# A change to a kernel

A Trainium2 kernel in raw Bass. Each change is traced through the code before it is run; then its result is given, and at the end why.

## The inputs

From the reference program:

~~~python
kernel_name = 'mk_adaln_d1_jaxref_r4_a360af'
_drawn_inputs = setup_inputs
def setup_inputs(seed: int=0):
    np.random.seed(seed)
    _w = jnp.asarray
    def _L0_attn_setup():
        import jax, jax.numpy as jnp
        import numpy as np
        EPS = 1e-15
        HEAD_DIM = 32
        PAD_VAL = 1.0
        key = jax.random.key(seed)
        k1, k2, k3, k4 = jax.random.split(key, 4)
        B, N, C = (2, 1024, 512)
        s = 1.0 / np.sqrt(C).astype(np.float32)
        x = jax.random.normal(k1, (B, N, C), jnp.float32)
        w_qkv = jax.random.normal(k2, (3 * C, C), jnp.float32) * s
        w_proj = jax.random.normal(k3, (C, C), jnp.float32) * s
        b_proj = jax.random.normal(k4, (C,), jnp.float32) * 0.01
        return {'x': x, 'w_qkv': w_qkv, 'w_proj': w_proj, 'b_proj': b_proj}
    _L0_attn_in = _L0_attn_setup()
    def _L0_ffn_setup():
        import jax, jax.numpy as jnp
        import numpy as np
        E = 8
        K = 2
        DIM = 512
        INTER = 352
        N_SHARED = 2
        STD = 0.02
        key = jax.random.key(seed)
        ks = jax.random.split(key, 9)
        B, S = (2, 512)
        return {'x': jax.random.normal(ks[0], (B, S, DIM), dtype=jnp.float32), 'gate_w': jax.random.normal(ks[1], (E, DIM), dtype=jnp.float32) * STD, 'router_bias': jnp.zeros((E,), dtype=jnp.float32), 'W1': jax.random.normal(ks[2], (E, DIM, INTER), dtype=jnp.float32) * STD, 'W3': jax.random.normal(ks[3], (E, DIM, INTER), dtype=jnp.float32) * STD, 'W2': jax.random.normal(ks[4], (E, INTER, DIM), dtype=jnp.float32) * STD, 'sw1': jax.random.normal(ks[5], (N_SHARED * INTER, DIM), dtype=jnp.float32) * STD, 'sw3': jax.random.normal(ks[6], (N_SHARED * INTER, DIM), dtype=jnp.float32) * STD, 'sw2': jax.random.normal(ks[7], (DIM, N_SHARED * INTER), dtype=jnp.float32) * STD}
    _L0_ffn_in = _L0_ffn_setup()
    _L0_c = _w((lambda *s: np.random.randn(*s).astype(np.float32) * 0.05)(4, 512))
    _L0_wmod = _w((lambda *s: np.random.randn(*s).astype(np.float32) * 0.05)(512, 6 * 512) * 512 ** (-0.5))
    _d = {'L0_attn_x': _L0_attn_in['x'], 'L0_attn_w_qkv': _L0_attn_in['w_qkv'], 'L0_attn_w_proj': _L0_attn_in['w_proj'], 'L0_attn_b_proj': _L0_attn_in['b_proj'], 'L0_ffn_gate_w': _L0_ffn_in['gate_w'], 'L0_ffn_router_bias': _L0_ffn_in['router_bias'], 'L0_ffn_W1': _L0_ffn_in['W1'], 'L0_ffn_W3': _L0_ffn_in['W3'], 'L0_ffn_W2': _L0_ffn_in['W2'], 'L0_ffn_sw1': _L0_ffn_in['sw1'], 'L0_ffn_sw3': _L0_ffn_in['sw3'], 'L0_ffn_sw2': _L0_ffn_in['sw2'], 'L0_c': _L0_c, 'L0_wmod': _L0_wmod}
    _x0 = _d['L0_attn_x']
    _d['L0_attn_x'] = jax.random.normal(jax.random.fold_in(jax.random.key(seed), 1), (4, 1024, 512), dtype=_x0.dtype)
    del _x0
    return _d
def setup_inputs(seed=0):
    import zlib
    import numpy as np
    out = dict(_drawn_inputs(seed))
    spreads = {'L0_ffn_router_bias': (0.0, 0.8)}
    factors = {'L0_attn_w_qkv': 5.444,
     'L0_attn_w_proj': 5.11,
     'L0_attn_b_proj': 8.0,
     'L0_ffn_gate_w': 8.0,
     'L0_ffn_W1': 7.974,
     'L0_ffn_W3': 7.808,
     'L0_ffn_W2': 7.806,
     'L0_ffn_sw1': 4.003,
     'L0_ffn_sw3': 3.918,
     'L0_ffn_sw2': 3.91,
     'L0_c': 2.848,
     'L0_wmod': 2.84}
    for name, (base, spread) in spreads.items():
        noise = np.random.default_rng([zlib.crc32(name.encode()), seed]).standard_normal(out[name].shape)
        drawn = base * np.exp(spread * noise) if base else spread * noise
        out[name] = jnp.asarray(drawn.astype(out[name].dtype))
    for name, factor in factors.items():
        out[name] = (out[name] * factor).astype(out[name].dtype)
    return out
~~~

## The kernel

This version passes the check below. Parts that the changes do not touch are left out, as marked.

~~~python
from contextlib import ExitStack
import concourse.bass as bass
from concourse import mybir
F32 = mybir.dt.float32
F16 = mybir.dt.float16
I32 = mybir.dt.int32
U32 = mybir.dt.uint32
ALU = mybir.AluOpType
ACT = mybir.ActivationFunctionType
AX = mybir.AxisListType
P = 128
B, N, C = 4, 1024, 512
HEAD = 32
T = B * N
TILES = T // P
BT = N // P
KC = C // P
E, TOP = 8, 2
INTER = 352
SHARED = 704
SH_TILES = 6
SH_HALF = SHARED - 5 * P
SLOT_TILES = (T * TOP + E * (P - 1)) // P
SLOTS = SLOT_TILES * P
SCALE = 64.0
VK_SCALE = 1.0 / SCALE ** 3
GRP = 4
VKW = P + 4
IT = 3
LN_EPS, DEN_EPS, SUM_EPS = 1e-5, 1e-15, 1e-12
SA, CA = range(2)
GAB, SB, CB = range(3)
UP_COLS = KC * 2 * SHARED
SH_COLS = UP_COLS + SH_TILES * C
PIECE = SH_COLS // TILES
LAG = BT
TAIL = LAG + 3
STEPS_PER_SLOT = 2
TAIL_STEPS = STEPS_PER_SLOT * TAIL
CHUNKS = TILES // 2
EARLY = 8
EARLY_STEPS = SH_TILES * EARLY
X_RING, QT_RING, HT_RING, XR_RING, X2_RING, H2T_RING, STAGE_RING, W_RING, Y_RING, YB = 4, 9, 3, 2, 3, 3, 6, 4, 4, 8
WP = 2 * KC + 3
W13_COLS = KC * 2 * 2 * INTER
W_COLS = W13_COLS + IT * 2 * C
CONSTS = 5
PAIRS = TOP * TILES
PAIR_RING = 8
PAIRS_PER_STEP = 6
PAIRS_FROM = TAIL_STEPS + 4
PICKED = 4
BIG = 1e30
LIST_STEP = PAIRS_FROM + (PAIRS + PAIRS_PER_STEP - 1) // PAIRS_PER_STEP
GB_LOADS = 16 * (3 + B)
MODS = 6
class Parts:
    pass
def at_least(eng, sem, count):
    if count > 0:
        eng.wait_ge(sem, count)
def ring_use(i, ring):
    return 16 * (i // ring + 1)
def ring_uses(total, j, ring):
    return 16 * len(range(j, total, ring))
def split_matmul(nc, out, lhs, rhs, first, last):
    (lh, ll), (rh, rl) = lhs, rhs
    nc.tensor.matmul(out, lh, rh, start=first, stop=False, skip_group_check=True)
    nc.tensor.matmul(out, lh, rl, start=False, stop=False, skip_group_check=True)
    return nc.tensor.matmul(out, ll, rh, start=False, stop=last, skip_group_check=True)
def rows_of(dram, i):
    return dram[i * P:(i + 1) * P, :]
def tile(i):
    return 0 <= i < TILES
def w_piece(m, p):
    e, q = p // WP, p % WP
    if q < 2 * KC:
        k, which = q // 2, q % 2
        return (m.w1_d, m.w3_d)[which][e, k * P:(k + 1) * P, :], m.w13[:, e, k, :, which * INTER:(which + 1) * INTER], P, INTER
    k = q - 2 * KC
    rows = min(P, INTER - k * P)
    return m.w2_d[e, k * P:k * P + rows, :], m.w2[0:rows, e, k, :, :], rows, C
def w_turn(q):
    if q < TAIL_STEPS:
        return range(q, q + 1)
    left, steps, i = E * WP - TAIL_STEPS, EARLY_STEPS - TAIL_STEPS, q - TAIL_STEPS
    return range(TAIL_STEPS + left * i // steps, TAIL_STEPS + left * (i + 1) // steps)
def down_due(q):
    return q >= SH_TILES and q % SH_TILES == (1 if q < TAIL_STEPS else 2) and q // SH_TILES != EARLY
def pair_turn(q):
    first = PAIRS_PER_STEP * (q - PAIRS_FROM)
    return range(min(max(first, 0), PAIRS), min(max(first + PAIRS_PER_STEP, 0), PAIRS))
def step_width(j):
    return P if j < SH_TILES - 1 else SH_HALF
def early_turn(q):
    c, j = q // SH_TILES - EARLY, q % SH_TILES
    late, total = CHUNKS - EARLY, 2 * EARLY
    first, last = total * c // late, total * (c + 1) // late
    at = first + {1: 0, 3: 1, 4: 2, 5: 3}.get(j, last)
    return at if at < last else None
def combine_order():
    out = []
    for n in range(EARLY, CHUNKS):
        turns = [early_turn(q) for q in range(SH_TILES * n, SH_TILES * (n + 1))]
        out += [t for t in turns if t is not None] + [2 * n, 2 * n + 1]
    return out
def sync_program(nc, m, sp):
    def load_x(i):
        if tile(i):
            at_least(sp, m.cen_done, i - X_RING + 1)
            sp.dma_start(m.xb[:, i % X_RING, :], rows_of(m.x, i)).then_inc(m.x_loaded[i % X_RING], 16)
    def load_sh(i):
        if tile(i):
            at_least(sp, m.s_lo, i - 1)
            sp.dma_start(m.sstage[:, i % 2, :], m.sh_flat[:, i * PIECE:(i + 1) * PIECE]).then_inc(m.s_loaded[i % 2], 16)
    def turn_h(i):
        if tile(i):
            sp.wait_ge(m.h_lo, i + 1)
            at_least(sp, m.q_done, i - HT_RING + 1)
            sp.dma_start_transpose(m.ht[:, i % HT_RING, :, :], m.hl[:, i % 2, :, :].rearrange("p s n -> p (s n)")).then_inc(m.ht_loaded[i % HT_RING], 16)
    def turn_o(t):
        if tile(t):
            sp.wait_ge(m.o_lo, t + 1)
            at_least(sp, m.y_done, t - 1)
            sp.dma_start_transpose(m.ot[:, t % 2, :, :], m.ol[:, t % 2, :, :].rearrange("p s n -> p (s n)")).then_inc(m.ot_loaded[t % 2], 16)
    def turn_h2(t):
        if tile(t):
            sp.wait_ge(m.h2_lo, t + 1)
            at_least(sp, m.l_done, t - H2T_RING + 1)
            if t >= H2T_RING:
                sp.wait_ge(m.h2t_stored[t % H2T_RING], ring_use(t - H2T_RING, H2T_RING))
            rows = m.hl2[:, t % 2, :, :].rearrange("p s n -> p (s n)")
            sp.dma_start_transpose(m.h2t[:, t % H2T_RING, :, :], rows).then_inc(m.h2t_loaded[t % H2T_RING], 16)
            sp.dma_start(rows_of(m.h2_d, t), rows).then_inc(m.hl2_stored[t % 2], 16)
    def load_xr(t):
        if tile(t):
            at_least(sp, m.xg_done, t - XR_RING + 1)
            sp.dma_start(m.xr[:, t % XR_RING, :], rows_of(m.x, t)).then_inc(m.xr_loaded[t % XR_RING], 16)
    def store_x2(t):
        if tile(t):
            sp.wait_ge(m.x2_done, t + 1)
            sp.dma_start(rows_of(m.x2_d, t), m.x2[:, t % X2_RING, :]).then_inc(m.x2_stored[t % X2_RING], 16)
    def store_h2t(t):
        if tile(t):
            sp.wait_ge(m.h2t_loaded[t % H2T_RING], ring_use(t, H2T_RING))
            sp.dma_start(m.h2t_d[t], m.h2t[:, t % H2T_RING, :, :].rearrange("p j n -> p (j n)")).then_inc(m.h2t_stored[t % H2T_RING], 16)
    def load_rows_f(b):
        at_least(sp, m.h_done, 8 * b - 8)
        for r, src in ((SA, m.mod_d[b, 0:C]), (CA, m.mod_d[b, C:2 * C])):
            sp.dma_start(m.rows_f[:, b % 2, r, :], src.partition_broadcast(P)).then_inc(m.rows_f_loaded[b % 2], 16)
    def load_rows_b(b):
        at_least(sp, m.h2_done, 8 * b - 8)
        at_least(sp, m.wp_mul, KC * b)
        sp.dma_start(m.rows_ga[:, :], m.mod_d[b, 2 * C:3 * C].partition_broadcast(P)).then_inc(m.rows_b_loaded[b % 2], 16)
        for r, src in ((GAB, m.gab_d[b, :]), (SB, m.mod_d[b, 3 * C:4 * C]), (CB, m.mod_d[b, 4 * C:5 * C])):
            sp.dma_start(m.rows_b[:, b % 2, r, :], src.partition_broadcast(P)).then_inc(m.rows_b_loaded[b % 2], 16)
    def load_wp(b, k):
        p = KC * b + k
        at_least(sp, m.wp_lo, p - 1)
        sp.dma_start(m.wp_raw[:, p % 2, :], m.wproj_t[k * P:(k + 1) * P, :]).then_inc(m.wp_loaded[p % 2], 16)
    def load_h(n):
        if n >= CHUNKS:
            return
        at_least(sp, m.up_done, SH_TILES * (n - 1))
        for u in range(2):
            t = 2 * n + u
            sp.wait_ge(m.h2t_stored[t % H2T_RING], ring_use(t, H2T_RING))
            sp.dma_start(m.s_ht[:, n % 2, u, :, :].rearrange("p j n -> p (j n)"), m.h2t_d[t]).then_inc(m.s_ht_loaded[n % 2], 16)
    def load_xs(n):
        for u in range(2):
            t = 2 * n + u
            at_least(sp, m.s_xs_stored[u], 16 * n)
            sp.wait_ge(m.x2_stored[t % X2_RING], ring_use(t, X2_RING))
            sp.dma_start(m.s_xs[:, u, :], rows_of(m.x2_d, t)).then_inc(m.s_xs_loaded[u], 16)
    def store_xs(n):
        for u in range(2):
            sp.wait_ge(m.s_xs_done, 2 * n + u + 1)
            sp.dma_start(rows_of(m.x2s_d if n < EARLY else m.out, 2 * n + u), m.s_xs[:, u, :]).then_inc(m.s_xs_stored[u], 16)
    def shared_step(q):
        n, j = q // SH_TILES, q % SH_TILES
        if j == 1:
            load_h(n + 1)
        if j == 4 and n >= 1:
            store_xs(n - 1)
            load_xs(n)
# ... lines 186 to 193 left out
    for s in range(-3, TILES + TAIL):
# ... lines 195 to 228 left out
        if s == TILES - 1:
            sp.wait_ge(m.ht_loaded[(TILES - 1) % HT_RING], ring_use(TILES - 1, HT_RING))
            load_h(0)
        if s == TILES:
# ... lines 233 to 244 left out
    def turn_g(t):
        if t < SLOT_TILES:
            sp.wait_ge(m.gathered[t % 2], ring_use(t, 2))
            at_least(sp, m.h3_done, t - 1)
            sp.dma_start_transpose(m.xt[:, t % 2, :, :], m.g[:, t % 2, :]).then_inc(m.xt_loaded[t % 2], 16)
    def store_y(t):
        sp.wait_ge(m.ey_ready, t + 1)
        sp.dma_start(rows_of(m.y_d, t), m.y[:, t % 2, :]).then_inc(m.y_stored[t % 2], 16)
    turn_g(0)
    turn_g(1)
# ... lines 255 to 264 left out
    def load_xc(r):
        if r < 2 * EARLY:
            at_least(sp, m.out_stored[r % Y_RING], 16 * (r // Y_RING))
            sp.dma_start(m.xc[:, r % Y_RING, :], rows_of(m.x2s_d, r)).then_inc(m.xc_loaded[r % Y_RING], 16)
    def store_out(r):
        sp.wait_ge(m.c_added, r + 1)
        sp.dma_start(rows_of(m.out, r), m.xc[:, r % Y_RING, :]).then_inc(m.out_stored[r % Y_RING], 16)
    for b in range(B):
        sp.dma_start(m.gb4[:, b, :], m.mod_d[b, 5 * C:6 * C].partition_broadcast(P)).then_inc(m.s_gb_loaded, 16)
# ... lines 274 to 289 left out
    for j in range(Y_RING):
        sp.wait_ge(m.out_stored[j], ring_uses(2 * EARLY, j, Y_RING))
def gpsimd_program(nc, m, pool):
    order = combine_order()
    steps = 0
    def step(instruction):
        nonlocal steps
        steps += 1
        instruction.then_inc(m.consts, 1)
        pool.wait_ge(m.consts, steps)
    def deviation(i):
        if tile(i):
            pool.wait_ge(m.stat, 3 * i + 3)
            pool.tensor_tensor(m.rstd[:, i % 4, :], m.rstd[:, i % 4, :], m.minus_half[:, :], ALU.pow).then_inc(m.rstd_done, 1)
    def shift(i):
        if tile(i):
            pool.wait_ge(m.scaled, i + 1)
            at_least(pool, m.h_lo, i - 1)
            pool.tensor_tensor(m.h[:, i % 2, :], m.cen[:, i % 2, :], m.rows_f[:, (i // BT) % 2, SA, :], ALU.add).then_inc(m.h_done, 1)
    def deviation2(t):
        if tile(t):
            pool.wait_ge(m.stat2, 3 * t + 3)
            pool.tensor_tensor(m.rstd2[:, t % 2, :], m.rstd2[:, t % 2, :], m.minus_half[:, :], ALU.pow).then_inc(m.rstd2_done, 1)
    def shift2(t):
        if tile(t):
            pool.wait_ge(m.scaled2, t + 1)
            at_least(pool, m.h2_lo, t - 1)
            pool.tensor_tensor(m.h2[:, t % 2, :], m.cen2[:, t % 2, :], m.rows_b[:, (t // BT) % 2, SB, :], ALU.add).then_inc(m.h2_done, 1)
    def add_bias(t):
        if tile(t):
            if t % BT == 0:
                pool.wait_ge(m.rows_b_loaded[(t // BT) % 2], 64 * (t // BT // 2 + 1))
            pool.wait_ge(m.xr_loaded[t % XR_RING], ring_use(t, XR_RING))
            at_least(pool, m.x2_done, t - 1)
            pool.tensor_tensor(m.xg[:, t % 2, :], m.xr[:, t % XR_RING, :], m.rows_b[:, (t // BT) % 2, GAB, :], ALU.add).then_inc(m.xg_done, 1)
    def o_low(t):
        if tile(t):
            pool.wait_ge(m.o_hi, t + 1)
            pool.tensor_tensor(m.ol[:, t % 2, 1, :], m.o_sb[:, t % 2, :], m.ol[:, t % 2, 0, :], ALU.subtract).then_inc(m.o_lo, 1)
    def wp_scale(b, k):
        p = KC * b + k
        if k == 0:
            pool.wait_ge(m.rows_b_loaded[b % 2], 64 * (b // 2 + 1))
        pool.wait_ge(m.wp_loaded[p % 2], ring_use(p, 2))
        pool.tensor_tensor(m.wp_raw[:, p % 2, :], m.wp_raw[:, p % 2, :], m.rows_ga[:, :], ALU.mult).then_inc(m.wp_mul, 1)
    step(pool.memset(m.minus_half[:, :], -0.5))
# ... lines 336 to 378 left out
    pool.wait_ge(m.r_consts, 11)
    pool.tensor_copy(m.values[:, :, :, 0:2], m.whole[:, :, :].unsqueeze(1).to_broadcast([P, TOP, TILES, 2])).then_inc(m.r_consts, 1)
    def w_low(p):
        _, dst, rows, cols = w_piece(m, p)
        pool.wait_ge(m.w_hi, p + 1)
        pool.wait_ge(m.w_scaled, p - TAIL_STEPS + 1)
        pool.tensor_tensor(dst[:, 1, :], m.w_stage[0:rows, p % W_RING, 0:cols], dst[:, 0, :], ALU.subtract).then_inc(m.w_lo, 1)
    pool.wait_ge(m.w_lo, TAIL_STEPS)
    for p in range(TAIL_STEPS, E * WP):
        w_low(p)
    def gather(t):
        if t < SLOT_TILES:
            at_least(pool, m.xt_loaded[t % 2], 16 * (t // 2))
            pool.indirect_dma_start(m.g[:, t % 2, :], None, m.h2_d,
                                    bass.IndirectOffsetOnAxis(ap=m.slot_token[:, t:t + 1], axis=0)).then_inc(m.gathered[t % 2], 16)
    pool.wait_ge(m.listed, 1)
    pool.wait_ge(m.w_lo, E * WP)
    for t in range(SLOT_TILES):
        gather(t)
    for j in range(2):
        pool.wait_ge(m.y_stored[j], ring_uses(SLOT_TILES, j, 2))
    def fetch(i):
        if i < len(order):
            r = i % YB
            if i >= YB:
                before = order[i - YB]
                pool.wait_ge(m.c_added if before < 2 * EARLY else m.s_t1_done, before + 1)
            for k in range(TOP):
                pool.indirect_dma_start(m.yb[:, r, k, :], None, m.y_d,
                                        bass.IndirectOffsetOnAxis(ap=m.slot[:, k, order[i]:order[i] + 1], axis=0)).then_inc(m.y_loaded[i % Y_RING], 16)
    def y_sum(i):
        r = i % YB
        pool.wait_ge(m.y_loaded[i % Y_RING], 2 * ring_use(i, Y_RING))
        pool.tensor_tensor(m.yb[:, r, 0, :], m.yb[:, r, 0, :], m.yb[:, r, 1, :], ALU.add).then_inc(m.y_summed, 1)
    for i in range(2):
        fetch(i)
    for i in range(len(order)):
        fetch(i + 2)
        y_sum(i)
def vector_program(nc, m, v):
    order = combine_order()
    place_of = {t: i for i, t in enumerate(order)}
    def stats(i):
        if tile(i):
            v.wait_ge(m.x_loaded[i % X_RING], ring_use(i, X_RING))
            v.bn_stats(m.st[:, i % 4, :], m.xb[:, i % X_RING, :]).then_inc(m.stat, 1)
            v.wait_ge(m.stat, 3 * i + 1)
            v.bn_aggr(m.mv[:, i % 4, :], m.st[:, i % 4, :]).then_inc(m.stat, 1)
            v.wait_ge(m.stat, 3 * i + 2)
            at_least(v, m.scaled, i - 3)
            v.tensor_scalar(m.rstd[:, i % 4, :], m.mv[:, i % 4, 1:2], LN_EPS, None, ALU.add).then_inc(m.stat, 1)
    def centre(i):
        if tile(i):
            if i % BT == 0 and i:
                v.wait_ge(m.rows_f_loaded[(i // BT) % 2], 32 * ((i // BT - 1) // 2 + 1) if (i // BT) % 2 else 32 * (i // BT // 2))
            v.wait_ge(m.stat, 3 * i + 2)
            at_least(v, m.h_done, i - 1)
            v.scalar_tensor_tensor(out=m.cen[:, i % 2, :], in0=m.xb[:, i % X_RING, :], scalar=m.mv[:, i % 4, 0:1],
                                   in1=m.rows_f[:, (i // BT) % 2, CA, :], op0=ALU.subtract, op1=ALU.mult).then_inc(m.cen_done, 1)
    def h_low(i):
        if tile(i):
            v.wait_ge(m.h_hi, i + 1)
            v.tensor_tensor(m.hl[:, i % 2, 1, :], m.h[:, i % 2, :], m.hl[:, i % 2, 0, :], ALU.subtract).then_inc(m.h_lo, 1)
    def k_low(i):
        if tile(i):
            v.wait_ge(m.k_hi, i + 1)
            v.scalar_tensor_tensor(out=m.k_sb[:, i % 2, 1, :], in0=m.ps_k[:, :], scalar=0.0, in1=m.k_sb[:, i % 2, 0, :],
                                   op0=ALU.max, op1=ALU.subtract).then_inc(m.k_lo, 1)
    def v_low(i):
        if tile(i):
            v.wait_ge(m.v_hi, i + 1)
            v.tensor_tensor(m.v_sb[:, i % 2, 1, :, 0:P], m.ps_v[:, :].rearrange("p (g n) -> p g n", g=GRP),
                            m.v_sb[:, i % 2, 0, :, 0:P], ALU.subtract).then_inc(m.v_lo, 1)
    def q_low(i):
        if tile(i):
            v.wait_ge(m.q_hi, i + 1)
            v.scalar_tensor_tensor(out=m.qt[:, i % QT_RING, 1, :, :], in0=m.ps_q[:, :, :], scalar=0.0, in1=m.qt[:, i % QT_RING, 0, :, :],
                                   op0=ALU.max, op1=ALU.subtract).then_inc(m.q_lo, 1)
    def key_value_sums(b):
# ... lines 458 to 463 left out
        for g in range(GRP):
            v.tensor_tensor(m.vk_tmp[:, g, 0:P], m.ps_vk[g // 2][:, g % 2, 0:P], m.head_mask[:, :], ALU.mult).then_inc(m.vk_part, 1)
            v.tensor_scalar(m.vk_tmp[:, g, P:VKW], m.heads[:, :], m.ps_vk[g // 2][:, g % 2, P:P + 1], None, ALU.mult).then_inc(m.vk_part, 1)
        v.wait_ge(m.vk_part, 10 * b + 8)
        v.tensor_copy(m.vk[:, b % 2, 0, :, :], m.vk_tmp[:, :, :]).then_inc(m.vk_part, 1)
        v.wait_ge(m.vk_part, 10 * b + 9)
        v.tensor_tensor(m.vk[:, b % 2, 1, :, :], m.vk_tmp[:, :, :], m.vk[:, b % 2, 0, :, :], ALU.subtract).then_inc(m.vk_part, 1)
    def sh_low(i):
        if tile(i):
            v.wait_ge(m.s_hi, i + 1)
            cols = slice(i * PIECE, (i + 1) * PIECE)
            v.scalar_tensor_tensor(out=m.sh[:, 1, cols], in0=m.sstage[:, i % 2, :], scalar=SCALE, in1=m.sh[:, 0, cols],
                                   op0=ALU.mult, op1=ALU.subtract).then_inc(m.s_lo, 1)
    def divide(t):
        if tile(t):
            v.wait_ge(m.o_done, t + 1)
            v.tensor_scalar(m.den[:, :, :, :], m.ps_o[:, :, 0:2 * VKW].rearrange("p b (g n) -> p b g n", g=2)[:, :, :, P:VKW],
                            DEN_EPS, None, ALU.add).then_inc(m.div, 1)
            v.wait_ge(m.div, 4 * t + 1)
            v.reciprocal(m.den[:, :, :, :], m.den[:, :, :, :]).then_inc(m.div, 1)
# ... lines 484 to 489 left out
    def residual(t):
        if tile(t):
            v.wait_ge(m.y_done, t + 1)
            v.wait_ge(m.xg_done, t + 1)
            if t >= X2_RING:
                v.wait_ge(m.x2_stored[t % X2_RING], ring_use(t - X2_RING, X2_RING))
                v.wait_ge(m.cen2_done, t - X2_RING + 1)
            v.scalar_tensor_tensor(out=m.x2[:, t % X2_RING, :], in0=m.ps_y[:, :], scalar=1.0 / SCALE, in1=m.xg[:, t % 2, :],
                                   op0=ALU.mult, op1=ALU.add).then_inc(m.x2_done, 1)
    def stats2(t):
        if tile(t):
            v.wait_ge(m.x2_done, t + 1)
            v.bn_stats(m.st2[:, t % 2, :], m.x2[:, t % X2_RING, :]).then_inc(m.stat2, 1)
            v.wait_ge(m.stat2, 3 * t + 1)
            v.bn_aggr(m.mv2[:, t % 2, :], m.st2[:, t % 2, :]).then_inc(m.stat2, 1)
            v.wait_ge(m.stat2, 3 * t + 2)
            at_least(v, m.scaled2, t - 1)
            v.tensor_scalar(m.rstd2[:, t % 2, :], m.mv2[:, t % 2, 1:2], LN_EPS, None, ALU.add).then_inc(m.stat2, 1)
    def centre2(t):
        if tile(t):
            if t % BT == 0:
                v.wait_ge(m.rows_b_loaded[(t // BT) % 2], 64 * (t // BT // 2 + 1))
            v.wait_ge(m.stat2, 3 * t + 2)
            at_least(v, m.h2_done, t - 1)
            v.scalar_tensor_tensor(out=m.cen2[:, t % 2, :], in0=m.x2[:, t % X2_RING, :], scalar=m.mv2[:, t % 2, 0:1],
                                   in1=m.rows_b[:, (t // BT) % 2, CB, :], op0=ALU.subtract, op1=ALU.mult).then_inc(m.cen2_done, 1)
    def h2_low(t):
        if tile(t):
            v.wait_ge(m.h2_hi, t + 1)
            v.tensor_tensor(m.hl2[:, t % 2, 1, :], m.h2[:, t % 2, :], m.hl2[:, t % 2, 0, :], ALU.subtract).then_inc(m.h2_lo, 1)
    def wp_low(b, k):
        p = KC * b + k
        v.wait_ge(m.wp_hi, p + 1)
        v.scalar_tensor_tensor(out=m.wproj[:, b % 2, k, 1, :], in0=m.wp_raw[:, p % 2, :], scalar=SCALE, in1=m.wproj[:, b % 2, k, 0, :],
                               op0=ALU.mult, op1=ALU.subtract).then_inc(m.wp_lo, 1)
    def split_low(n):
        dst = m.pieces[n][1]
        v.wait_ge(m.stage_hi, n + 1)
        v.scalar_tensor_tensor(out=dst[:, 1, :], in0=m.stage[:, n % STAGE_RING, :], scalar=SCALE, in1=dst[:, 0, :],
                               op0=ALU.mult, op1=ALU.subtract).then_inc(m.stage_lo, 1)
    def multiply(q):
        n, j = q // SH_TILES, q % SH_TILES
        v.wait_ge(m.silu, q + 1)
        if j < SH_TILES - 1:
            v.scalar_tensor_tensor(out=m.s_act[:, q % 2, :], in0=m.ps_h[j % 3][:, 1, :], scalar=1.0 / SCALE,
                                   in1=m.s_act[:, q % 2, :], op0=ALU.mult, op1=ALU.mult).then_inc(m.act_done, 1)
        else:
            v.wait_ge(m.h3c_done, n + 1)
            v.tensor_tensor(m.s_act[0:SH_HALF, q % 2, :], m.s_h3c[0:SH_HALF, :], m.s_act[0:SH_HALF, q % 2, :], ALU.mult).then_inc(m.act_done, 1)
    def low(q):
        if q < 0:
            return
        j = q % SH_TILES
        v.wait_ge(m.at_hi, q + 1)
        if j < SH_TILES - 1:
            v.tensor_tensor(m.s_at[:, j, 1, :], m.s_act[:, q % 2, :], m.s_at[:, j, 0, :], ALU.subtract).then_inc(m.at_lo, 1)
        else:
            v.tensor_tensor(m.s_at[SH_HALF:P, j, 0, :], m.s_act[0:SH_HALF, q % 2, :], m.s_at[0:SH_HALF, j, 0, :], ALU.subtract).then_inc(m.at_lo, 1)
    def add(n):
        for u in range(2):
            i, t = 2 * n + u, 2 * n + u
            v.wait_ge(m.sy_done, i + 1)
            if n == 0:
                v.wait_ge(m.s_gb_loaded, 48)
            v.wait_ge(m.act_done, SH_TILES * (n + 1))
            at_least(v, m.s_xs_done, i)
            if n < EARLY:
                v.scalar_tensor_tensor(out=m.s_t1[:, :], in0=m.ps_sy[u][:, 0:C], scalar=1.0 / SCALE, in1=m.s_gb[:, (t // BT) % 2, :],
                                       op0=ALU.mult, op1=ALU.mult).then_inc(m.s_t1_done, 1)
                v.wait_ge(m.s_t1_done, i + 1)
            else:
                r = place_of[t] % YB
                v.wait_ge(m.y_summed, place_of[t] + 1)
                v.scalar_tensor_tensor(out=m.s_t1[:, :], in0=m.ps_sy[u][:, 0:C], scalar=1.0 / SCALE, in1=m.yb[:, r, 0, :],
                                       op0=ALU.mult, op1=ALU.add).then_inc(m.s_t1_done, 1)
                v.wait_ge(m.s_t1_done, i + 1)
                v.tensor_tensor(m.s_t1[:, :], m.s_t1[:, :], m.gb4[:, t // BT, :], ALU.mult).then_inc(m.s_scaled, 1)
                v.wait_ge(m.s_scaled, i + 1 - 2 * EARLY)
            v.wait_ge(m.s_xs_loaded[u], 16 * (n + 1))
            v.tensor_tensor(m.s_xs[:, u, :], m.s_t1[:, :], m.s_xs[:, u, :], ALU.add).then_inc(m.s_xs_done, 1)
    def w_low(p):
        _, dst, rows, cols = w_piece(m, p)
        v.wait_ge(m.w_hi, p + 1)
        v.scalar_tensor_tensor(out=dst[:, 1, :], in0=m.w_stage[0:rows, p % W_RING, 0:cols], scalar=SCALE, in1=dst[:, 0, :],
                               op0=ALU.mult, op1=ALU.subtract).then_inc(m.w_lo, 1)
    mod_steps = 0
    def mod_step(instruction):
        nonlocal mod_steps
        mod_steps += 1
        instruction.then_inc(m.mod_step, 1)
        v.wait_ge(m.mod_step, mod_steps)
    def clamp(j):
        mag, sgn, g = m.gate_tmp[:, 0:C], m.gate_tmp[:, C:2 * C], m.mod[:, j * C:(j + 1) * C]
        mod_step(v.tensor_scalar(sgn, g, 0.0, 2.0, ALU.is_ge, ALU.mult))
        mod_step(v.tensor_scalar(sgn, sgn, -1.0, None, ALU.add))
        mod_step(v.tensor_tensor(mag, g, sgn, ALU.mult))
        mod_step(v.tensor_scalar(mag, mag, 0.25, None, ALU.max))
        mod_step(v.tensor_tensor(g, mag, sgn, ALU.mult))
    for s in range(-3, TILES + TAIL):
# ... lines 589 to 593 left out
        if s == -2:
            v.wait_ge(m.bc_done, 2)
            v.tensor_scalar(m.rows_f[:, 0, CA, :], m.ps_o[:, 1, :], 1.0, None, ALU.add).then_inc(m.row0_done, 1)
            v.wait_ge(m.row0_done, 2)
        q_low(s - 1)
# ... lines 599 to 606 left out
        if s == -1:
            v.wait_ge(m.mod_done, 2)
            v.tensor_scalar(m.mod[:, C:2 * C], m.ps_o[0:B, 0, :], 1.0, None, ALU.add).then_inc(m.mod_copied, 1)
            for n in range(KC, 2 * KC):
                split_low(n)
# ... lines 612 to 667 left out
    def step(instruction):
        nonlocal steps
        steps += 1
        instruction.then_inc(m.r_step, 1)
        v.wait_ge(m.r_step, steps)
    def sum_logits():
        v.wait_ge(m.l_ready, TILES)
        v.tensor_tensor(m.logits[:, :, 0:E], m.logits[:, :, 0:E], m.logits[:, :, E:2 * E], ALU.add).then_inc(m.logits_ready, 1)
# ... lines 676 to 730 left out
    def pair(n):
        t, k, r = n // TOP, n % TOP, n % PAIR_RING
        at_least(v, m.pair_used, n - PAIR_RING + 1)
        v.tensor_scalar(m.lane_is[:, r, :], m.lane_no[:, :], m.part[:, 0, k, t:t + 1], None, ALU.is_equal).then_inc(m.pair_ready, 1)
        v.scalar_tensor_tensor(out=m.tile_is[:, r, :, :], in0=m.tile_no[:, :, :], scalar=m.part[:, 1, k, t:t + 1],
                               in1=m.values[:, k, t, :].unsqueeze(1).to_broadcast([P, SLOT_TILES, 4]),
                               op0=ALU.is_equal, op1=ALU.mult).then_inc(m.pair_ready, 1)
    def list_tokens():
        v.wait_ge(m.pair_used, PAIRS)
        step(v.tensor_copy(m.listing[:, :, :], m.ps_list))
        step(v.scalar_tensor_tensor(out=m.tokenf[:, :], in0=m.listing[:, :, 0], scalar=float(P), in1=m.listing[:, :, 1],
                                    op0=ALU.mult, op1=ALU.add))
        step(v.tensor_copy(m.slot_token[:, :], m.tokenf[:, :]))
        step(v.tensor_tensor(m.tokenf[:, :], m.listing[:, :, 2], m.listing[:, :, 3], ALU.add))
        v.tensor_scalar(m.slot_weight[:, :], m.tokenf[:, :], 1.0 / SCALE ** 2, None, ALU.mult).then_inc(m.listed, 1)
    def name_tiles():
        v.wait_ge(m.r_consts, 7)
        step(v.tensor_tensor(m.passed[:, :, :], m.ends[0:1, :].unsqueeze(1).to_broadcast([1, SLOT_TILES, E]),
                             m.tile_at[:, :].unsqueeze(2).to_broadcast([1, SLOT_TILES, E]), ALU.is_le))
        step(v.reduce_sum(m.eidf[:, :], m.passed[:, :, :], AX.X))
        step(v.tensor_scalar(m.eidf[:, :], m.eidf[:, :], float(E - 1), None, ALU.min))
        step(v.tensor_copy(m.eid[:, :], m.eidf[:, :]))
    beside = {TAIL_STEPS: (pick,), TAIL_STEPS + 1: (weigh,), TAIL_STEPS + 2: (add_runs,), TAIL_STEPS + 3: (place, name_tiles)}
# ... lines 754 to 761 left out
        if down_due(q):
            add(q // SH_TILES - 1)
        if q == LIST_STEP:
            list_tokens()
    low(EARLY_STEPS - 1)
    v.memset(m.a[:, :, INTER:IT * P], 0.0).then_inc(m.a_padded, 1)
    def e_multiply(t):
        v.wait_ge(m.h3_done, t + 1)
        v.wait_ge(m.e_silu, t + 1)
        v.scalar_tensor_tensor(out=m.a[:, t % 2, 0:INTER], in0=m.ps_h3[:, 0:INTER], scalar=1.0 / SCALE, in1=m.a[:, t % 2, 0:INTER],
                               op0=ALU.mult, op1=ALU.mult).then_inc(m.e_act, 1)
    def e_low(t):
        v.wait_ge(m.e_at_hi, t + 1)
        v.tensor_tensor(m.at[:, t % 2, 1, :, :], m.ps_a[:, :, :], m.at[:, t % 2, 0, :, :], ALU.subtract).then_inc(m.e_at_lo, 1)
    e_multiply(0)
    add(EARLY - 1)
    for t in range(1, SLOT_TILES):
        e_low(t - 1)
        e_multiply(t)
    e_low(SLOT_TILES - 1)
    def combine(t):
        i = place_of[t]
        if t == 0:
            v.wait_ge(m.s_gb_loaded, GB_LOADS)
        v.wait_ge(m.y_summed, i + 1)
        v.tensor_tensor(m.yb[:, i % YB, 1, :], m.yb[:, i % YB, 0, :], m.gb4[:, t // BT, :], ALU.mult).then_inc(m.c_scaled, 1)
        v.wait_ge(m.c_scaled, t + 1)
        v.wait_ge(m.xc_loaded[t % Y_RING], ring_use(t, Y_RING))
        v.tensor_tensor(m.xc[:, t % Y_RING, :], m.yb[:, i % YB, 1, :], m.xc[:, t % Y_RING, :], ALU.add).then_inc(m.c_added, 1)
    for q in range(EARLY_STEPS, SH_TILES * CHUNKS):
        n, j = q // SH_TILES, q % SH_TILES
        multiply(q)
        if q > EARLY_STEPS:
            low(q - 1)
        if down_due(q):
            add(n - 1)
        t = early_turn(q)
        if t is not None:
            combine(t)
    low(SH_TILES * CHUNKS - 1)
    add(CHUNKS - 1)
def scalar_program(nc, m, act):
    def scale(i):
        if tile(i):
            act.wait_ge(m.cen_done, i + 1)
            act.wait_ge(m.rstd_done, i + 1)
            act.activation(m.cen[:, i % 2, :], m.cen[:, i % 2, :], ACT.Copy, scale=m.rstd[:, i % 4, :]).then_inc(m.scaled, 1)
    def h_high(i):
        if tile(i):
            act.wait_ge(m.h_done, i + 1)
            if i >= 2:
                act.wait_ge(m.ht_loaded[(i - 2) % HT_RING], ring_use(i - 2, HT_RING))
            act.activation(m.hl[:, i % 2, 0, :], m.h[:, i % 2, :], ACT.Copy).then_inc(m.h_hi, 1)
    def k_high(i):
        if tile(i):
            act.wait_ge(m.k_done, i + 1)
            at_least(act, m.vk_done, i - 1)
            act.activation(m.k_sb[:, i % 2, 0, :], m.ps_k[:, :], ACT.Relu).then_inc(m.k_hi, 1)
    def v_high(i):
        if tile(i):
            act.wait_ge(m.v_done, i + 1)
            at_least(act, m.vk_done, i - 1)
            act.activation(m.v_sb[:, i % 2, 0, :, 0:P], m.ps_v[:, :].rearrange("p (g n) -> p g n", g=GRP), ACT.Copy).then_inc(m.v_hi, 1)
    def q_high(i):
        if tile(i):
            act.wait_ge(m.q_done, i + 1)
            at_least(act, m.o_done, i - QT_RING + 1)
            act.activation(m.qt[:, i % QT_RING, 0, :, :], m.ps_q[:, :, :], ACT.Relu).then_inc(m.q_hi, 1)
    def sh_high(i):
        if tile(i):
            act.wait_ge(m.s_loaded[i % 2], ring_use(i, 2))
            act.activation(m.sh[:, 0, i * PIECE:(i + 1) * PIECE], m.sstage[:, i % 2, :], ACT.Copy, scale=SCALE).then_inc(m.s_hi, 1)
    def o_high(t):
        if tile(t):
            act.wait_ge(m.div, 4 * t + 4)
            if t >= 2:
                act.wait_ge(m.ot_loaded[t % 2], ring_use(t - 2, 2))
            act.activation(m.ol[:, t % 2, 0, :], m.o_sb[:, t % 2, :], ACT.Copy).then_inc(m.o_hi, 1)
    def scale2(t):
        if tile(t):
            act.wait_ge(m.cen2_done, t + 1)
            act.wait_ge(m.rstd2_done, t + 1)
            act.activation(m.cen2[:, t % 2, :], m.cen2[:, t % 2, :], ACT.Copy, scale=m.rstd2[:, t % 2, :]).then_inc(m.scaled2, 1)
    def h2_high(t):
        if tile(t):
            act.wait_ge(m.h2_done, t + 1)
            if t >= 2:
                act.wait_ge(m.hl2_stored[t % 2], ring_use(t - 2, 2))
                act.wait_ge(m.h2t_loaded[(t - 2) % H2T_RING], ring_use(t - 2, H2T_RING))
            act.activation(m.hl2[:, t % 2, 0, :], m.h2[:, t % 2, :], ACT.Copy).then_inc(m.h2_hi, 1)
    def logits_out(t):
        if tile(t):
            act.wait_ge(m.l_done, t + 1)
            act.activation(m.logits[:, t, :], m.ps_l[:, :], ACT.Copy, scale=1.0 / SCALE).then_inc(m.l_ready, 1)
    def wp_high(b, k):
        p = KC * b + k
        act.wait_ge(m.wp_mul, p + 1)
        if k == 0:
            at_least(act, m.y_done, 8 * b - 8)
        act.activation(m.wproj[:, b % 2, k, 0, :], m.wp_raw[:, p % 2, :], ACT.Copy, scale=SCALE).then_inc(m.wp_hi, 1)
    def load_stage(n):
        at_least(act, m.stage_lo, n - STAGE_RING + 1)
        act.dma_start(m.stage[:, n % STAGE_RING, :], m.pieces[n][0]).then_inc(m.stage_loaded[n % STAGE_RING], 16)
    def split_high(n):
        act.wait_ge(m.stage_loaded[n % STAGE_RING], ring_use(n, STAGE_RING))
        act.activation(m.pieces[n][1][:, 0, :], m.stage[:, n % STAGE_RING, :], ACT.Copy, scale=SCALE).then_inc(m.stage_hi, 1)
    def activate(q):
        n, j = q // SH_TILES, q % SH_TILES
        act.wait_ge(m.up_done, q + 1)
        at_least(act, m.at_lo, q - 1)
        if j < SH_TILES - 1:
            act.activation(m.s_act[:, q % 2, :], m.ps_h[j % 3][:, 0, :], ACT.Silu, scale=1.0 / SCALE).then_inc(m.silu, 1)
        else:
            at_least(act, m.s_xs_done, 2 * n)
            act.activation(m.s_h3c[0:SH_HALF, :], m.ps_h[j % 3][SH_HALF:P, 0, :], ACT.Copy, scale=1.0 / SCALE).then_inc(m.h3c_done, 1)
            act.activation(m.s_act[0:SH_HALF, q % 2, :], m.ps_h[j % 3][0:SH_HALF, 0, :], ACT.Silu, scale=1.0 / SCALE).then_inc(m.silu, 1)
    def high(q):
        if q < 0:
            return
        n, j = q // SH_TILES, q % SH_TILES
        w = step_width(j)
        act.wait_ge(m.act_done, q + 1)
        if j == 0:
            at_least(act, m.sy_done, 2 * n)
        act.activation(m.s_at[0:w, j, 0, :], m.s_act[0:w, q % 2, :], ACT.Copy).then_inc(m.at_hi, 1)
    def w_load(p):
        if p < E * WP:
            at_least(act, m.w_lo, p - W_RING + 1)
            src, _, rows, cols = w_piece(m, p)
            act.dma_start(m.w_stage[0:rows, p % W_RING, 0:cols], src).then_inc(m.w_loaded[p % W_RING], 16)
    def w_high(p):
# ... lines 893 to 897 left out
        if p == (E - 2) * WP:
            act.wait_ge(m.listed, 1)
        act.wait_ge(m.w_loaded[p % W_RING], ring_use(p, W_RING))
        staged = m.w_stage[0:rows, p % W_RING, 0:cols]
        act.activation(dst[:, 0, :], staged, ACT.Copy, scale=SCALE).then_inc(m.w_hi, 1)
# ... lines 903 to 985 left out
    def e_silu(t):
        act.wait_ge(m.h1_done, t + 1)
        at_least(act, m.at_done, t - 1)
        act.activation(m.a[:, t % 2, 0:INTER], m.ps_h1[:, 0:INTER], ACT.Silu, scale=1.0 / SCALE).then_inc(m.e_silu, 1)
    def e_high(t):
        act.wait_ge(m.at_done, t + 1)
        at_least(act, m.ey_done, t - 1)
        act.activation(m.at[:, t % 2, 0, :, :], m.ps_a[:, :, :], ACT.Copy).then_inc(m.e_at_hi, 1)
    def e_out(t):
        act.wait_ge(m.ey_done, t + 1)
        at_least(act, m.y_stored[t % 2], 16 * (t // 2))
        act.activation(m.y[:, t % 2, :], m.ps_ey[:, 0:C], ACT.Copy, scale=m.slot_weight[:, t:t + 1]).then_inc(m.ey_ready, 1)
# ... lines 998 to 1014 left out
def tensor_program(nc, m, pe):
    def project_k(i):
        if tile(i):
            pe.wait_ge(m.ht_loaded[i % HT_RING], ring_use(i, HT_RING))
            at_least(pe, m.k_lo, i)
            if i == 0:
                pe.wait_ge(m.stage_lo, KC)
            for k in range(KC):
                mm = split_matmul(nc, m.ps_k[:, :], (m.ht[:, i % HT_RING, k, :], m.ht[:, i % HT_RING, KC + k, :]),
                                  (m.wqkv[:, k, 0, C:2 * C], m.wqkv[:, k, 1, C:2 * C]), k == 0, k == KC - 1)
            mm.then_inc(m.k_done, 1)
    def project_v(i):
        if tile(i):
            at_least(pe, m.v_lo, i)
            if i == 0:
                pe.wait_ge(m.stage_lo, 2 * KC)
            for k in range(KC):
                mm = split_matmul(nc, m.ps_v[:, :], (m.ht[:, i % HT_RING, k, :], m.ht[:, i % HT_RING, KC + k, :]),
                                  (m.wqkv[:, k, 0, 2 * C:3 * C], m.wqkv[:, k, 1, 2 * C:3 * C]), k == 0, k == KC - 1)
            mm.then_inc(m.v_done, 1)
    def project_q(i):
        if tile(i):
            at_least(pe, m.q_lo, i)
            if i == 0:
                pe.wait_ge(m.stage_lo, 3 * KC)
            for g in range(GRP):
                for k in range(KC):
                    mm = split_matmul(nc, m.ps_q[:, g, :], (m.wqkv[:, k, 0, g * P:(g + 1) * P], m.wqkv[:, k, 1, g * P:(g + 1) * P]),
                                      (m.ht[:, i % HT_RING, k, :], m.ht[:, i % HT_RING, KC + k, :]), k == 0, k == KC - 1)
            mm.then_inc(m.q_done, 1)
# ... lines 1045 to 1073 left out
    def project_out(t):
        if tile(t):
            b = t // BT
            pe.wait_ge(m.ot_loaded[t % 2], ring_use(t, 2))
            at_least(pe, m.x2_done, t)
            pe.wait_ge(m.wp_lo, KC * (b + 1))
            for k in range(KC):
                mm = split_matmul(nc, m.ps_y[:, :], (m.ot[:, t % 2, k, :], m.ot[:, t % 2, KC + k, :]),
                                  (m.wproj[:, b % 2, k, 0, :], m.wproj[:, b % 2, k, 1, :]), k == 0, k == KC - 1)
            mm.then_inc(m.y_done, 1)
    def logits(t):
        if tile(t):
            pe.wait_ge(m.h2t_loaded[t % H2T_RING], ring_use(t, H2T_RING))
            pe.wait_ge(m.div, 4 * min(t + 4, TILES))
            at_least(pe, m.l_ready, t)
            for k in range(KC):
                nc.tensor.matmul(m.ps_l[:, :], m.h2t[:, t % H2T_RING, k, :], m.gate[:, k, :], start=k == 0, stop=False, skip_group_check=True)
                mm = nc.tensor.matmul(m.ps_l[:, 0:E], m.h2t[:, t % H2T_RING, KC + k, :], m.gate[:, k, 0:E], start=False, stop=k == KC - 1, skip_group_check=True)
            mm.then_inc(m.l_done, 1)
    def modulate(j):
        for k in range(KC):
            pe.wait_ge(m.wmod_loaded[k], 32 if j >= 2 else 16)
            mm = nc.tensor.matmul(m.ps_mod[j], m.sct[:, k, :], m.wmod[:, k, j * C:(j + 1) * C], start=k == 0, stop=k == KC - 1)
        mm.then_inc(m.mod_done, 1)
    def up(q):
        n, j = q // SH_TILES, q % SH_TILES
        if j == 0:
            pe.wait_ge(m.s_ht_loaded[n % 2], 2 * ring_use(n, 2))
        at_least(pe, m.act_done, q - 2)
        if q == 2:
# ... lines 1104 to 1176 left out
    def expert_of(t):
        return pe.value_load(m.eid[0:1, t:t + 1], min_val=0, max_val=E - 1)
    def e_up(t):
        expert = expert_of(t)
        pe.wait_ge(m.xt_loaded[t % 2], ring_use(t, 2))
        for which, ps, done in ((0, m.ps_h1, m.h1_done), (1, m.ps_h3, m.h3_done)):
            at_least(pe, m.e_act, t)
# ... lines 1184 to 1189 left out
    def e_turn(t):
        pe.wait_ge(m.e_act, t + 1)
        at_least(pe, m.e_at_lo, t)
        for k in range(IT):
            mm = nc.tensor.transpose(m.ps_a[:, k, :], m.a[:, t % 2, k * P:(k + 1) * P], m.ident[:, :])
        mm.then_inc(m.at_done, 1)
    def e_down(t):
        expert = expert_of(t)
        pe.wait_ge(m.e_at_lo, t + 1)
        at_least(pe, m.ey_ready, t)
        for k in range(IT):
            w = min(P, INTER - k * P)
            mm = split_matmul(nc, m.ps_ey[:, 0:C], (m.at[0:w, t % 2, 0, k, :], m.at[0:w, t % 2, 1, k, :]),
                              (m.w2[0:w, bass.ds(expert, 1), k, 0, :].rearrange("p o n -> p (o n)"),
                               m.w2[0:w, bass.ds(expert, 1), k, 1, :].rearrange("p o n -> p (o n)")), k == 0, k == IT - 1)
        mm.then_inc(m.ey_done, 1)
# ... lines 1206 to 1227 left out
def place_buffers(nc, m):
# ... lines 1229 to 1241 left out
    FIRST = (nc.sbuf_base + 31) // 32 * 32
    END = nc.sbuf_usable_end
    KEPT = FIRST + 5792
    SHARED_AT = KEPT + 2 * SH_COLS * 2
    W_STAGE_AT = SHARED_AT + 26624
    W_AT = W_STAGE_AT + W_RING * C * 4
    W_END = W_AT + E * W_COLS * 2
    BACK_AT = W_AT + 2 * W_COLS * 2 + 96
    NAMES_AT = W_AT + (E - 2) * W_COLS * 2
# ... lines 1251 to 1253 left out
    m.slot = sb("slot", [P, TOP, TILES], I32)
# ... lines 1255 to 1330 left out
    m.before = sb("before", [P, P], F16)
# ... lines 1332 to 1351 left out
    m.whole = sb("whole", [P, TILES, 2], I32)
    m.values = sb("values", [P, TOP, TILES, 4], F16)
    m.lane_is = sb("lane_is", [P, PAIR_RING, P], F16)
    m.tile_is = sb("tile_is", [P, PAIR_RING, SLOT_TILES, 4], F16)
# ... lines 1356 to 1364 left out
    sb = region(W_AT, W_END)
    m.yb = sb("yb", [P, YB, TOP, C], F32)
    m.xc = sb("xc", [P, Y_RING, C], F32)
    m.gb4 = sb("gb4", [P, B, C], F32)
    m.s_h3c = m.s_t1[:, 0:2 * P]
def name_semaphores(m, sem):
    def ring(name, n):
        return [sem(f"{name}{j}") for j in range(n)]
    m.c_loaded, m.silu_done, m.rep_done, m.bc_done = sem("c_loaded"), sem("silu_done"), sem("rep_done"), sem("bc_done")
    m.row0_done = sem("row0_done")
    m.wmod_loaded, m.stage_loaded = ring("wmod_loaded", KC), ring("stage_loaded", STAGE_RING)
    m.stage_hi, m.stage_lo = sem("stage_hi"), sem("stage_lo")
    m.mod_done, m.mod_copied, m.mod_step, m.mod_stored = sem("mod_done"), sem("mod_copied"), sem("mod_step"), sem("mod_stored")
    m.consts = sem("consts")
    m.x_loaded, m.s_loaded, m.ht_loaded = ring("x_loaded", X_RING), ring("s_loaded", 2), ring("ht_loaded", HT_RING)
    m.rows_f_loaded, m.rows_b_loaded, m.wp_loaded = ring("rows_f_loaded", 2), ring("rows_b_loaded", 2), ring("wp_loaded", 2)
    m.stat, m.rstd_done, m.cen_done, m.scaled = sem("stat"), sem("rstd_done"), sem("cen_done"), sem("scaled")
    m.h_done, m.h_hi, m.h_lo = sem("h_done"), sem("h_hi"), sem("h_lo")
    m.k_done, m.k_hi, m.k_lo = sem("k_done"), sem("k_hi"), sem("k_lo")
    m.v_done, m.v_hi, m.v_lo = sem("v_done"), sem("v_hi"), sem("v_lo")
    m.q_done, m.q_hi, m.q_lo = sem("q_done"), sem("q_hi"), sem("q_lo")
    m.vk_done, m.vk_part, m.s_hi, m.s_lo = sem("vk_done"), sem("vk_part"), sem("s_hi"), sem("s_lo")
    m.xr_loaded, m.ot_loaded, m.h2t_loaded = ring("xr_loaded", XR_RING), ring("ot_loaded", 2), ring("h2t_loaded", H2T_RING)
    m.x2_stored, m.hl2_stored, m.h2t_stored = ring("x2_stored", X2_RING), ring("hl2_stored", 2), ring("h2t_stored", H2T_RING)
    m.xg_done, m.o_done, m.div, m.o_hi, m.o_lo = sem("xg_done"), sem("o_done"), sem("div"), sem("o_hi"), sem("o_lo")
    m.y_done, m.x2_done, m.stat2, m.rstd2_done = sem("y_done"), sem("x2_done"), sem("stat2"), sem("rstd2_done")
    m.cen2_done, m.scaled2, m.h2_done, m.h2_hi, m.h2_lo = sem("cen2_done"), sem("scaled2"), sem("h2_done"), sem("h2_hi"), sem("h2_lo")
    m.l_done, m.l_ready, m.wp_mul, m.wp_hi, m.wp_lo = sem("l_done"), sem("l_ready"), sem("wp_mul"), sem("wp_hi"), sem("wp_lo")
    m.s_ht_loaded, m.s_xs_loaded, m.s_xs_stored = ring("s_ht_loaded", 2), ring("s_xs_loaded", 2), ring("s_xs_stored", 2)
    m.s_gb_loaded, m.up_done, m.silu, m.h3c_done = sem("s_gb_loaded"), sem("up_done"), sem("silu"), sem("h3c_done")
    m.act_done, m.at_hi, m.at_lo, m.sy_done = sem("act_done"), sem("at_hi"), sem("at_lo"), sem("sy_done")
    m.s_t1_done, m.s_xs_done = sem("s_t1_done"), sem("s_xs_done")
    m.logits_ready, m.scores_ready, m.r_step, m.r_consts = sem("logits_ready"), sem("scores_ready"), sem("r_step"), sem("r_consts")
    m.both_ready, m.ranks_done = sem("both_ready"), sem("ranks_done")
    m.pair_ready, m.pair_used, m.listed = sem("pair_ready"), sem("pair_used"), sem("listed")
    m.w_loaded, m.w_hi, m.w_scaled, m.w_lo = ring("w_loaded", W_RING), sem("w_hi"), sem("w_scaled"), sem("w_lo")
    m.gathered, m.xt_loaded, m.y_stored = ring("gathered", 2), ring("xt_loaded", 2), ring("y_stored", 2)
    m.h1_done, m.h3_done, m.e_silu, m.e_act = sem("h1_done"), sem("h3_done"), sem("e_silu"), sem("e_act")
    m.a_padded, m.at_done, m.e_at_hi, m.e_at_lo = sem("a_padded"), sem("at_done"), sem("e_at_hi"), sem("e_at_lo")
    m.ey_done, m.ey_ready = sem("ey_done"), sem("ey_ready")
    m.y_loaded, m.xc_loaded, m.out_stored = ring("y_loaded", Y_RING), ring("xc_loaded", Y_RING), ring("out_stored", Y_RING)
    m.y_summed, m.s_scaled, m.c_scaled, m.c_added = sem("y_summed"), sem("s_scaled"), sem("c_scaled"), sem("c_added")
def adaln_block(nc, x, wqkv_t, wproj_t, b_proj, gate_t, router_bias, w1_d, w3_d, w2_d, sh_flat, c_t, wmod_d, out):
    m = Parts()
    m.x, m.wqkv_t, m.wproj_t, m.b_proj, m.gate_t, m.router_bias = x, wqkv_t, wproj_t, b_proj, gate_t, router_bias
    m.w1_d, m.w3_d, m.w2_d, m.sh_flat, m.c_t, m.wmod_d, m.out = w1_d, w3_d, w2_d, sh_flat, c_t, wmod_d, out
    def dram(name, shape, dt):
        return nc.dram_tensor(name, shape, dt).ap()
    m.x2_d, m.x2s_d, m.h2_d = dram("x2_d", (T, C), F32), dram("x2s_d", (T, C), F32), dram("h2_d", (T, 2 * C), F16)
    m.h2t_d, m.y_d = dram("h2t_d", (TILES, P, 2 * C), F16), dram("y_d", (SLOTS, C), F32)
    m.mod_d, m.gab_d = dram("mod_d", (B, 6 * C), F32), dram("gab_d", (B, C), F32)
    with ExitStack() as ctx:
        name_semaphores(m, lambda name: ctx.enter_context(nc.semaphore(name)))
        place_buffers(nc, m)
        def ps(name, shape):
            return ctx.enter_context(nc.psum_tensor(name, shape, F32))
        bank_k, bank_v, bank_q = ps("ps_kh", [P, C]), ps("ps_vh", [P, C]), ps("ps_qh", [P, C])
        bank_s = [ps(f"ps_vs{j}", [P, C]) for j in range(2)]
        bank_o, bank_y = ps("ps_o", [P, 2, C]), ps("ps_y", [P, C])
        m.ps_k, m.ps_v, m.ps_q = bank_k, bank_v, bank_q[:, :].rearrange("p (g n) -> p g n", g=GRP)
        m.ps_vk = [bank_s[j][:, 0:2 * (P + 1)].rearrange("p (g n) -> p g n", g=2) for j in range(2)]
        m.ps_o, m.ps_y = bank_o, bank_y
        m.ps_l = bank_o[:, 1, 2 * VKW:2 * VKW + 2 * E]
        m.ps_mod = [bank_y[0:B, :], bank_o[0:B, 0, :], bank_o[0:B, 1, :], bank_y[0:B, :], bank_o[0:B, 0, :], bank_o[0:B, 1, :]]
        m.mod_slots = {3: (2, 3), 4: (4, 5)}
        m.ps_h = [b[:, :].rearrange("p (s n) -> p s n", s=2) for b in (bank_k, bank_v, bank_q)]
        m.ps_sy = bank_s
        m.ps_r = bank_o[:, 0, :].rearrange("p (s n) -> p s n", s=2)
        m.ps_list = bank_o[:, 1, 0:4 * SLOT_TILES].rearrange("p (t n) -> p t n", n=4)
        m.ps_h1, m.ps_h3 = bank_o[:, 0, :], bank_o[:, 1, :]
        m.ps_a = bank_y[:, 0:IT * P].rearrange("p (k n) -> p k n", k=IT)
        m.ps_ey = bank_s[1]
        m.pieces = [(m.wqkv_t[k * P:(k + 1) * P, w * C:(w + 1) * C], m.wqkv[:, k, :, w * C:(w + 1) * C]) for w in (1, 2, 0) for k in range(KC)]
        with nc.Block() as block:
            @block.sync
            def _(sp):
                sync_program(nc, m, sp)
            @block.gpsimd
            def _(pool):
                gpsimd_program(nc, m, pool)
            @block.vector
            def _(v):
                vector_program(nc, m, v)
            @block.scalar
            def _(act):
                scalar_program(nc, m, act)
            @block.tensor
            def _(pe):
                tensor_program(nc, m, pe)
def kernel(L0_attn_x, L0_attn_w_qkv, L0_attn_w_proj, L0_attn_b_proj, L0_ffn_gate_w, L0_ffn_router_bias, L0_ffn_W1,
# ... lines 1455 to 1458 left out
    def t(a):
        return np.ascontiguousarray(np.asarray(a).T)
# ... lines 1461 to 1476 left out
    handles = {k: nc.dram_tensor(f"in_{k}", v.shape, mybir.dt.from_np(v.dtype), kind="ExternalInput").ap() for k, v in arrays.items()}
    out = nc.dram_tensor("out_0", (T, C), F32, kind="ExternalOutput").ap()
# ... lines 1479 to 1482 left out
~~~

## The check

Each version is built for the chip and then run in the instruction-level simulator with its race detector on. The run must end, and the outputs must be finite and agree with the reference within bounds. A version can fail by a data race, a semaphore race, a deadlock, NaN or inf, wrong values, a read of memory that it has not written, or a refusal by the build. The simulator fills memory that was never written with NaN and refuses most reads of bytes that still belong to an earlier tile. The race detector takes semaphore waits and drains, with what follows from them, as order. Queue order serves between TensorE's matmuls and transposes, except in the row-tile case below; on another engine it does not order a compute instruction's write after an earlier compute instruction's read, whatever the distance. It also counts as data races, when nothing orders them, two engines on one PSUM bank and 32-partition quadrant, reads included; two matmuls from different row tiles of one tiling mode into one bank and quadrant; and two Pool instructions in which different Q7 cores both read or both write the same 16 partitions, the cores being counted from each operand's start partition. A wait on an engine's compute instruction covers its earlier compute instructions. Most reads of SBUF or PSUM bytes last written under another tensor's name are refused, padding included.

## Change 1, to the kernel above

~~~diff
--- before.py
+++ after.py
@@ -403,18 +403,19 @@
             if i >= YB:
                 before = order[i - YB]
                 pool.wait_ge(m.c_added if before < 2 * EARLY else m.s_t1_done, before + 1)
-            for k in range(TOP):
-                pool.indirect_dma_start(m.yb[:, r, k, :], None, m.y_d,
-                                        bass.IndirectOffsetOnAxis(ap=m.slot[:, k, order[i]:order[i] + 1], axis=0)).then_inc(m.y_loaded[i % Y_RING], 16)
-    def y_sum(i):
+            pool.indirect_dma_start(m.yb[:, r, 0, :], None, m.y_d,
+                                    bass.IndirectOffsetOnAxis(ap=m.slot[:, 0, order[i]:order[i] + 1], axis=0)).then_inc(m.y_loaded[i % Y_RING], 16)
+    def fetch_onto(i):
         r = i % YB
-        pool.wait_ge(m.y_loaded[i % Y_RING], 2 * ring_use(i, Y_RING))
-        pool.tensor_tensor(m.yb[:, r, 0, :], m.yb[:, r, 0, :], m.yb[:, r, 1, :], ALU.add).then_inc(m.y_summed, 1)
-    for i in range(2):
+        pool.wait_ge(m.y_loaded[i % Y_RING], 2 * ring_use(i, Y_RING) - 16)
+        pool.indirect_dma_start(m.yb[:, r, 0, :], None, m.y_d,
+                                bass.IndirectOffsetOnAxis(ap=m.slot[:, 1, order[i]:order[i] + 1], axis=0),
+                                compute_op=ALU.add).then_inc(m.y_loaded[i % Y_RING], 16)
+    for i in range(3):
         fetch(i)
     for i in range(len(order)):
-        fetch(i + 2)
-        y_sum(i)
+        fetch_onto(i)
+        fetch(i + 3)
 def vector_program(nc, m, v):
     order = combine_order()
     place_of = {t: i for i, t in enumerate(order)}
@@ -559,7 +560,7 @@
                 v.wait_ge(m.s_t1_done, i + 1)
             else:
                 r = place_of[t] % YB
-                v.wait_ge(m.y_summed, place_of[t] + 1)
+                v.wait_ge(m.y_loaded[place_of[t] % Y_RING], 2 * ring_use(place_of[t], Y_RING))
                 v.scalar_tensor_tensor(out=m.s_t1[:, :], in0=m.ps_sy[u][:, 0:C], scalar=1.0 / SCALE, in1=m.yb[:, r, 0, :],
                                        op0=ALU.mult, op1=ALU.add).then_inc(m.s_t1_done, 1)
                 v.wait_ge(m.s_t1_done, i + 1)
@@ -783,7 +784,7 @@
         i = place_of[t]
         if t == 0:
             v.wait_ge(m.s_gb_loaded, GB_LOADS)
-        v.wait_ge(m.y_summed, i + 1)
+        v.wait_ge(m.y_loaded[i % Y_RING], 2 * ring_use(i, Y_RING))
         v.tensor_tensor(m.yb[:, i % YB, 1, :], m.yb[:, i % YB, 0, :], m.gb4[:, t // BT, :], ALU.mult).then_inc(m.c_scaled, 1)
         v.wait_ge(m.c_scaled, t + 1)
         v.wait_ge(m.xc_loaded[t % Y_RING], ring_use(t, Y_RING))
~~~

### Trace

1. The hunks in order.
 - Pool `fetch(i)`: one gather (`m.slot[:, 0, ...]`) into `m.yb[:, r, 0, :]`, +16 on `m.y_loaded[i % Y_RING]`. The second gather goes away.
 - Pool `y_sum` becomes `fetch_onto(i)`: it waits `2 * ring_use(i, Y_RING) - 16`, then issues an accumulating gather of `m.slot[:, 1, ...]` onto the same half, +16 on the same semaphore.
 - Pool loops: prologue `range(3)`. Each trip is now `fetch_onto(i)` then `fetch(i + 3)`.
 - Vector `add`, else branch: the wait on `m.y_summed` becomes a wait on `m.y_loaded[place_of[t] % Y_RING]`.
 - Vector `combine`: the same replacement.

2. The order of places. EARLY = 8, CHUNKS = 16, `late` = 8, `total` = 16. For c = 0, `first, last` = 0, 2, and j = 1 gives 0, j = 3 gives 1, j = 4 gives 2, which is not below `last`. So `order` is 0, 1, 16, 17, 2, 3, 18, 19, ..., 14, 15, 30, 31, in all 32 places. Slot is i % 8 and semaphore is i % 4.

3. Is the new gather legal? It is issued from GpSimd, where the Trainium skill allows per-element accumulate during a DMA, and source and destination are both F32. Each partition row of the destination is named once, so the repeated-index hazard does not arise. The y_d rows were stored before any fetch, by `pool.wait_ge(m.y_stored[j], ring_uses(SLOT_TILES, j, 2))`. No objection here.

4. Does the accumulate read its base before the first gather has landed? For i = 0: `fetch(0)` brings y_loaded[0] to 16, and `fetch_onto(0)` waits 2*16 - 16 = 16. No other increment of y_loaded[0] has been issued at that point. For i = 4: the increments issued are fetch 0 (16), onto 0 (32), fetch 4 (48), and the wait is 2*32 - 16 = 48, the whole sum. For i = 31: ring_use = 128, the wait is 240, and 15 increments of 16 have been issued on y_loaded[3]. The full sum is needed each time, so the base has landed.

5. Slot reuse. `fetch(8)` is issued in trip 5 and waits `m.c_added >= order[0] + 1` = 1, which follows the final `combine(0)` add. `fetch(10)` waits `m.s_t1_done >= 17`, which follows the read of yb slot 2. `fetch(31)` in trip 28 waits on place 23, t = order[23] = 27, with s_t1_done 28. The old contents are consumed before the slot is refilled.

6. Half 1 of yb. Its DMA writer is gone, and `combine` writes it (`m.yb[:, i % YB, 1, :]`) before reading it behind `v.wait_ge(m.c_scaled, t + 1)`. The same half is rewritten at place i + 8, also a combine place since the pattern has period 4. That trip waits on loads that Pool issued after the c_added of place i, which orders the rewrite after the old read. No unwritten bytes are read.

7. Can it hang? Vector runs combine 0, combine 1, combine 2, then add(8) (t = 16, 17), then combine 3. So place 4 is consumed before place 2. `fetch(i + 3)` waits on the consumer of place i - 5, which needs loads only up to about place i - 3, and those accumulates were issued in earlier trips. For instance `fetch(10)` in trip 7 needs place 2, which needs place 4 loaded, and `fetch_onto(4)` was issued in trip 4. The last trips call `fetch(32)` and beyond, which do nothing. No cycle appears.

8. Now the Vector wait for place i. It asks y_loaded[i % 4] for 32 * (i // 4 + 1). The question is which increments can supply that count. By hand for the start:
 - prologue: fetch(0) on sem 0, fetch(1) on sem 1, fetch(2) on sem 2;
 - trip 0: wait y_loaded[0] >= 16, issue onto(0) on sem 0, then fetch(3) on sem 3;
 - trip 1: wait y_loaded[1] >= 16, issue onto(1) on sem 1, then fetch(4) on sem 0.
 `fetch(4)` has i = 4 < YB, so its ring wait is skipped. Nothing in trip 1 waits for onto(0): the only wait there is on y_loaded[1], which fetch(1) alone supplies.

9. So onto(0) and fetch(4) can be in flight together on y_loaded[0], which stands at 16. `combine(0)` waits `m.y_loaded[0] >= 32`. Sixteen more can come from onto(0), from fetch(4), or from a mixture. The Trainium skill states this danger for two DMAs sharing one semaphore: the later one's early engine completions fill the count before the earlier has landed, and DMAs through the same engine or queue are not ordered by it. The wait is therefore ambiguous.

10. Could another edge order fetch(4) after onto(0)? Candidates are the waits of trip 1 and the ring wait. For a middle place, i = 12: fetch(16) is issued in trip 13 and waits on the consumer of place 8 (t = order[8] = 4, c_added 5), while onto(12) was issued in trip 12 just before. The wait of trip 13 is y_loaded[1] >= 112, which concerns places 13, 9 and below. Neither mentions onto(12). The ordering is missing there too. In the last trips, fetch(31) in trip 28 is not ordered after onto(27) on y_loaded[3] either. Only places 28 to 31 have no later fetch.

11. Why the earlier form had no such overlap: `y_sum(i)` waited for the full 32 * (i // 4 + 1) on Pool, and `fetch(i + 4)` was issued in trip i + 2, after that wait. The removed `y_sum` carried exactly the wait that separated uses of a semaphore. The replacement wait, 16 lower, does not include the second gather; that one is awaited on Pool only in trip i + 4, through the 48 of step 4.

12. Does the Vector wait gain cover elsewhere? In `combine(0)` the preceding waits are `m.s_gb_loaded` and the multiply/low chain; none comes back to Pool before fetch(4) issues. The consequence of an early pass would be that `m.yb[:, 0, 0, :]` is read while onto(0) still modifies it, also a data race on those bytes. The root is the semaphore, and it exists from the first place.

13. `gpsimd_program` and `place_buffers` are partly left out; the fetch loops and every wait used above are printed, and yb's shape is unchanged.

14. Weighing. Legality, base ordering, slot reuse, half 1 and deadlock all close. What remains is the shared y_loaded semaphore: the wait for 32 in `combine(0)` can be met by onto(0) or by fetch(4), with no order between them, and this recurs for later places. Values may come out right if the simulated queue happens to finish in order, so the forecast is a report of a semaphore race, with the data race on yb as its consequence.

Verdict before the run: it fails with a semaphore race (chance of passing: 12 in 100).

### Result

The version failed with a semaphore race.

~~~text
SemaphoreRace: DVE (I-5441) waits for semaphore $239 y_loaded0 >= 32, which can be met by Pool (I-2594) (incremented it to 16), Pool (I-2604) (incremented it to 32) and also by Pool (I-2594) (incremented it to 16), Pool (I-2614) (incremented it to 48): on hardware the wait may pass after either.
~~~

## Trying a fix

Step 9 found this fault. The DVE wait for `y_loaded0 >= 32` should count `fetch(0)` (I-2594, to 16) and `fetch_onto(0)` (I-2604, to 32), but `fetch(4)` (I-2614, to 48) can stand in for the latter. The lowered wait in `fetch_onto` set it off; `fetch` must wait for the previous use's full count.

~~~diff
--- before.py
+++ after.py
@@ -401,4 +401,6 @@
         if i < len(order):
             r = i % YB
+            if i >= Y_RING:
+                pool.wait_ge(m.y_loaded[i % Y_RING], 2 * ring_use(i - Y_RING, Y_RING))
             if i >= YB:
                 before = order[i - YB]
~~~

Every `fetch(i)` from place 4 on now follows both landed gathers of place i - 4, so `fetch(4)` cannot supply the 32 that Vector awaits. The new wait concerns `fetch_onto(i - 4)`, issued one trip earlier and needing no later Pool instruction, so no deadlock is added. No semaphore or buffer is added. The remaining risk is a second fault in the accumulating gather, such as its values or its tracking, which the first message hid. Chance of passing: 88 in 100.

The patched version passed the check.

The run confirms that waiting for the earlier place's full count before `fetch` reuses the semaphore removes the ambiguity; the patched version was not run on a chip. The patch cures the fault. It gives up issuing `fetch(i + 3)` while `fetch_onto(i - 1)` is still in flight. A `y_loaded` ring of YB semaphores, with the slot-reuse waits, could be another mend, if enough semaphores are free; it is untested.

## Why change 1 failed

A wait for at least a count is sound when each increment that it does not count is ordered after the wait, or after the increments that it counts. This rule is settled from the tools' source. Before the change, the `y_sum` wait on Pool for `2 * ring_use(i, Y_RING)` supplied that order, since `fetch(i + 4)` came after it.

A chip would be exposed too. The Trainium skill's DMA page says that two DMAs in flight on one semaphore let the later one's early engine completions fill the count, with stale data seen on trn2. The failing version was not run on a chip.

The trace in hindsight. The forecast of the trace was right. Step 8 decided it by writing out the first trips, step 9 drew the ambiguity, and step 11 named the wait lost with `y_sum`. The counts of steps 4 and 10 hold on a recount: 48 for `fetch_onto(4)`, 112 for trip 13, and 240 with 15 increments for `fetch_onto(31)`. The data race on `m.yb` that step 12 derives was not reported separately. In the patched version the Vector wait covers the accumulate as well. The patch leaves the accumulating gather, the slot-reuse waits and the scratch write to half 1 alone, so its pass bears out the conclusions of steps 3 to 7 for the checker. None of them was run on a chip.

To carry over. When a change lowers, moves or removes a full-count wait on a semaphore that several DMAs share, go through every wait left on it. Check that each increment that a wait does not count is ordered after that wait, or after the increments that it counts.
